# A change to a kernel

A Trainium2 kernel in raw Bass. Each change is traced through the code before it is run; then its result is given, and at the end why.

## The inputs

From the reference program:

~~~python
kernel_name = 'mk_recurrent_d1_jaxref_r8_0afde5'
~~~

The reference program's inputs, by name, type and shape:

~~~text
L0_attn_x: float32 [32, 256, 128]
L0_attn_ln1_w: float32 [128]
L0_attn_ln1_b: float32 [128]
L0_attn_ln2_w: float32 [128]
L0_attn_ln2_b: float32 [128]
L0_attn_time_decay: float32 [128]
L0_attn_time_first: float32 [128]
L0_attn_tmk: float32 [128]
L0_attn_tmv: float32 [128]
L0_attn_tmr: float32 [128]
L0_attn_att_kw: float32 [128, 128]
L0_attn_att_vw: float32 [128, 128]
L0_attn_att_rw: float32 [128, 128]
L0_attn_att_ow: float32 [128, 128]
L0_attn_f_tmk: float32 [128]
L0_attn_f_tmr: float32 [128]
L0_attn_f_kw: float32 [512, 128]
L0_attn_f_rw: float32 [128, 128]
L0_attn_f_vw: float32 [128, 512]
L0_ffn_gate_w: float32 [8, 128]
L0_ffn_shared_gate: float32 [256, 128]
L0_ffn_shared_up: float32 [256, 128]
L0_ffn_shared_down: float32 [128, 256]
L0_ffn_r_gate: float32 [8, 256, 128]
L0_ffn_r_up: float32 [8, 256, 128]
L0_ffn_r_down: float32 [8, 128, 256]
~~~

## The kernel

This version passes the check below. Parts that the changes do not touch are left out, as marked.

~~~python
import concourse.bass as bass
from concourse import mybir
from contextlib import ExitStack
BATCH, SEQ, CH = 32, 256, 128
TOKENS = BATCH * SEQ
P = 128
CHUNK = 512
BPC = CHUNK // SEQ
TPC = CHUNK // P
CHUNKS = TOKENS // CHUNK
TILES = TOKENS // P
FFN = 512
FQ = FFN // P
# ... lines 14 to 52 stand in the diff
    first, places = 8 * E_STEP + E_PLACE, 8 * (CHUNKS - 1 - E_STEP) - E_PLACE
    for slot in slots[:2]:
        put(first, *slot)
    slots = slots[2:]
    for n, slot in enumerate(slots):
        put(first + n * places // len(slots), *slot)
    for c in range(7):
        put(8 * (CHUNKS - 1) + 1 + c, "Z", c)
    for c in range(7, 15):
        put(8 * CHUNKS + c - 7, "Z", c)
    put(8 * CHUNKS + 8, "Z", 15)
    put(8 * CHUNKS + 9, "Z", 16)
    return steps
PLAN = plan()
def program(nc, x, vecs, cst, att_w, f_kw, f_vw, gate_w, sh_up, sh_dn, ex_w, out):
    f32, i32 = mybir.dt.float32, mybir.dt.int32
    ALU, ACT, AX = mybir.AluOpType, mybir.ActivationFunctionType, mybir.AxisListType
    xs_dram = nc.dram_tensor("tokens_by_expert", [XTILES * P, XROW], f32, kind="Internal").ap()
    routed_dram = nc.dram_tensor("routed_out", [TOKENS, CH], f32, kind="Internal").ap()
    ctx = ExitStack()
    with ctx:
        def sb(name, width, dt=f32):
            return ctx.enter_context(nc.sbuf_tensor(name, [P, width], dt))
        def sem(name):
            return ctx.enter_context(nc.semaphore(name))
        def bank(name):
            return ctx.enter_context(nc.psum_tensor(name, [P, CHUNK], f32))
        XN = sb("xn", TILES * XROW)
        XT = sb("xt", TOKENS)
        VEC = sb("vectors", 12)
        CST = sb("consts", NCST)
        ATT = sb("att", 5 * CH)
        FKW = sb("fkw", FFN)
        FVW = sb("fvw", FQ * CH)
        GW = sb("gw", EXPERTS)
        SUP = sb("sup", 2 * EF)
        SDN = sb("sdn", EQ * CH)
        PAD = sb("pad_row", XROW)
        R2 = sb("r2", TILES)
# ... lines 92 to 98 stand in the diff
        NM, NB, SD = (sb(n, TILES) for n in ("nm", "nb", "sd"))
        MX, POSF, SC = sb("mx", TILES), sb("posf", TILES), sb("sc", TILES)
        RT = sb("rt", 8 * EXPERTS)
        Z1, D1 = sb("z1", CHUNK), sb("d1", CHUNK)
        H1 = sb("h1", BPC * (SEQ + 1))
        XK, XV, XR = sb("xk", CHUNK), sb("xv", CHUNK), sb("xr", CHUNK)
# ... lines 105 to 107 left out
        DN, TV = sb("den_num", 2 * CHUNK), sb("tanh_d_and_value", 2 * CHUNK)
        (DEN, NUM), (TT, N2) = ((t[:, 0:CHUNK], t[:, CHUNK:2 * CHUNK]) for t in (DN, TV))
        DD, LQ = sb("dd", CHUNK), sb("lq", CHUNK)
        TR, RW = sb("tr", CHUNK), sb("rw", CHUNK)
        X2, Z2 = sb("x2", CHUNK), sb("z2", CHUNK)
        BS2, MV2, SM2 = sb("x2_bs", TPC * 6), sb("x2_mv", TPC * 2), sb("x2_sm", 3 * TPC)
        H2 = sb("h2", BPC * (SEQ + 1))
        D2, XK2, XR2 = sb("d2", CHUNK), sb("xk2", CHUNK), sb("xr2", CHUNK)
        TF, UU = sb("tf", CHUNK), D2
        RK = sb("rk", 2 * CHUNK)
        KK = sb("kk", FQ * CHUNK)
        TG = [sb(f"tg{q}", CHUNK) for q in range(EQ)]
        HS = [sb(f"hs{u}", EQ * CHUNK) for u in range(2)]
        XS = [sb(f"xs{u}", XROW) for u in range(NXS)]
        EW = [sb(f"ew{u}", EXW) for u in range(NEW)]
        XHS = sb("xh", NXH * (P + CH))
        XH = [XHS[:, u * (P + CH):(u + 1) * (P + CH)] for u in range(NXH)]
        CAND, OH, CUM = (XHS[:, k * TILES * EXPERTS:(k + 1) * TILES * EXPERTS] for k in range(3))
        PX = [sb(f"px{u}", EF) for u in range(2)]
        HX = [sb(f"hx{u}", EF) for u in range(NHX)]
        SH = [EW[c][:, 0:CHUNK] for c in range(HELD)]
        RR = [EW[u][:, 0:CHUNK] for u in range(4)]
        BK, BV = bank("bank_k"), bank("bank_v")
        FA, FB = bank("bank_fa"), bank("bank_fb")
        BO = bank("bank_out")
        RING = [bank(f"bank_ring{u}") for u in range(3)]
        GU, BX = RING[0:2], RING[2]
        s_w = sem("vectors_constants_router_loaded")
        s_wa = sem("attention_and_shared_weights_loaded")
        s_fill = sem("xs_dram_filled")
        s_pad = sem("pad_row_made")
        s_init = sem("constants_made")
# ... lines 140 to 146 stand in the diff
        s_r2 = sem("r2")
        s_w0, s_w1 = sem("decay_exp"), sem("decay_negated")
        s_lg, s_rt, s_oh, s_rm = sem("logits"), sem("routing_chain"), sem("routing_side_chain"), sem("routing_prefix")
        s_sc = sem("scores_made")
        s_sct = [sem(f"rows_of_chunk{c}_scattered") for c in range(CHUNKS)]
        s_held = sem("held_results_moved")
        s_z1, s_z1t, s_h1, s_d1, s_mix = sem("z1"), sem("z1_transposed"), sem("h1"), sem("d1"), sem("mixed")
# ... lines 154 to 156 left out
        s_ev, s_aa, s_bb, s_n2 = sem("ev"), sem("aa"), sem("bb"), sem("n2")
# ... lines 158 to 165 left out
        s_kv, s_u, s_s = sem("kv"), sem("u"), sem("s")
        s_sg, s_tg, s_su, s_hs = sem("sh_gate"), sem("sh_silu"), sem("sh_up"), sem("sh_h")
        s_sd, s_sh = sem("sh_down"), sem("sh_out")
        s_xs = [sem(f"xs_loaded{u}") for u in range(NXS)]
        s_ew = [sem(f"expert_weights_loaded{u}") for u in range(NEW)]
        s_xsc, s_bx, s_xh = sem("xs_scaled"), sem("x_transposed_and_down"), sem("xh_copied")
        s_gu, s_px, s_hx, s_dn = sem("gate_up"), sem("x_gated"), sem("x_h"), sem("x_down")
        s_yo = [sem(f"y_scattered{u}") for u in range(NXH)]
# ... lines 174 to 181 left out
        def tiles(ap):
            return ap.rearrange("p (j c) -> p j c", j=TPC)
# ... lines 184 to 191 left out
        def part(t, c, w):
            return t[:, c * w:(c + 1) * w]
        rows_of_xn = XN[:, :].rearrange("p (n c) -> p n c", c=XROW)
        def xn(c):
            return rows_of_xn[:, c * TPC:(c + 1) * TPC, 0:CH]
        def xn_tile(t):
# ... lines 198 to 211 stand in the diff
        def sent(n):
            return sum(1 for m in range(2, n) if m % NXH == n % NXH)
        def ring(k):
            return RING[k % 3]
        def transposed(eng, t):
            if t < 4:
                eng.wait_ge(s_bx, t + 1)
            else:
                eng.wait_ge(s_dn, t - 3)
        block = ctx.enter_context(nc.Block())
        def settle(eng):
            eng.sem_inc(s_settled, 1)
# ... lines 224 to 232 stand in the diff
            sp.dma_start(xs_dram.rearrange("(n p) c -> p n c", p=P),
                         PAD[:, :].unsqueeze(1).to_broadcast([P, XTILES, XROW])).then_inc(s_fill, 16)
            sp.dma_start(out[0:ADDED * CHUNK, :], x[0:ADDED * CHUNK, :]).then_inc(s_pre, 16)
            def load_rows(n):
                if n >= NXS:
                    m = n - NXS + 2
                    sp.wait_ge(s_yo[m % NXH], 16 * (sent(m) + 1))
                sp.dma_start(XS[n % NXS][:, :], xs_dram[n * P:(n + 1) * P, :]).then_inc(s_xs[n % NXS], 16)
            def load_weights(n):
                if n >= NEW:
                    sp.wait_ge(s_dn, n - NEW + 1)
                e = nc.sync.value_load(ET[0:1, n:n + 1], min_val=0, max_val=EXPERTS - 1)
                sp.dma_start(EW[n % NEW][:, :], ex_w[bass.ds(e * P, P), :]).then_inc(s_ew[n % NEW], 16)
            sp.wait_ge(s_rt, RT_DONE)
            sp.wait_ge(s_held, HELD)
            for n in range(NEW):
                load_weights(n)
            for c in range(CHUNKS):
                sp.wait_ge(s_sct[c], 16 * TPC)
            for n in range(NEW + AHEAD):
                load_rows(n)
            for n in range(NEW, XTILES):
                load_weights(n)
                if n + AHEAD < XTILES:
                    load_rows(n + AHEAD)
            def load_final_routed(c):
                if c >= 4:
                    sp.wait_ge(s_fy, c - 3)
                sp.dma_start(tiles(RR[c % 4]), rows(routed_dram, c)).then_inc(s_fr_in[c % 4], 16)
            def store(c):
                sp.wait_ge(s_fo, c - ADDED + 1)
                sp.dma_start(rows(out, c), xn(c)).then_inc(s_last, 16)
            sp.wait_ge(s_xn, CHUNKS)
            for c in range(ADDED, CHUNKS):
                sp.dma_start(tiles(XI[c % 4][:, :]), rows(x, c)).then_inc(s_fx[c % 4], 16)
            for u in range(NXH):
                sp.wait_ge(s_yo[u], 16 * sum(1 for m in range(2, XTILES + 2) if m % NXH == u))
            for c in range(CHUNKS):
                load_final_routed(c)
            for c in range(ADDED, CHUNKS):
                store(c)
            for u in range(4):
                sp.wait_ge(s_out[u], 16 * (ADDED // 4))
            sp.wait_ge(s_last, 16 * (CHUNKS - ADDED))
        @block.tensor
# ... lines 278 to 308 stand in the diff
            def z1_transpose(c):
                pe.wait_ge(s_z1, c + 1)
                if c > 0:
                    pe.wait_ge(s_d, c)
                for j in range(TPC):
                    last = nc.tensor.transpose(part(BK, j, P), part(Z1, j, P), ident)
# ... lines 315 to 321 stand in the diff
                    pe.wait_ge(s_n2, c)
                nc.tensor.matmul(BV[:, :], part(ATT, 1, CH), XV[:, :], start=True, stop=True).then_inc(s_v, 1)
            def receptance(c):
                pe.wait_ge(s_mix, 3 * c + 3)
                if c > 1:
# ... lines 327 to 341 stand in the diff
            def z2_transpose(c):
                pe.wait_ge(s_z2, TPC * c + TPC)
                for j in range(TPC):
                    last = nc.tensor.transpose(part(FB, j, P), part(Z2, j, P), ident)
                last.then_inc(s_z2t, 1)
            def ffn_receptance(c):
                pe.wait_ge(s_mix2, 2 * c + 1)
                for j in range(TPC):
                    last = nc.tensor.matmul(part(FB, j, CH), part(XR2, j, P), part(ATT, 4, CH), start=True, stop=True)
                last.then_inc(s_fr, 1)
            def ffn_key(c, q):
                if q == 0:
                    pe.wait_ge(s_mix2, 2 * c + 2)
                    pe.wait_ge(s_tr, min(c + 2, CHUNKS))
                elif q == 1:
                    pe.wait_ge(s_tf, c + 1)
                else:
                    pe.wait_ge(s_rk, 4 * c + q - 1)
                nc.tensor.matmul((FA, FB)[q % 2][:, :], part(FKW, q, P), XK2[:, :], start=True, stop=True)\
                  .then_inc(s_fk, 1)
# ... lines 362 to 370 stand in the diff
                    for j in range(TPC):
                        last = nc.tensor.matmul(part(BO, j, CH), KK[:, q * CHUNK + j * P:q * CHUNK + (j + 1) * P],
                                                part(FVW, q, CH), start=(q + j == 0), stop=(q + j == FQ + TPC - 2))
                last.then_inc(s_kv, 1)
            def shared_down(m):
                pe.wait_ge(s_hs, 2 * m + 2)
                b, h = ring(5 * (m + 1) + 2), HS[m % 2]
                for j in range(TPC):
                    for q in range(EQ):
                        last = nc.tensor.matmul(part(b, j, CH), h[:, q * CHUNK + j * P:q * CHUNK + (j + 1) * P],
                                                part(SDN, q, CH), start=(q == 0), stop=(q == EQ - 1))
                last.then_inc(s_sd, 1)
            def shared_part(m, q):
                if q == 0:
                    if m > 1:
                        pe.wait_ge(s_sh, m - 1)
                    pe.wait_ge(s_xt, m + 1)
                else:
                    pe.wait_ge(s_tg, 2 * m + 1)
                nc.tensor.matmul(ring(5 * m + 3 * q)[:, :], part(SUP, q, P), part(XT, m, CHUNK), start=True, stop=True)\
                  .then_inc(s_sg, 1)
                if q == 1:
                    pe.wait_ge(s_hs, 2 * m + 1)
                elif m > 0:
                    pe.wait_ge(s_tg, 2 * m)
                nc.tensor.matmul(ring(5 * m + 3 * q + 1)[:, :], part(SUP, EQ + q, P), part(XT, m, CHUNK),
                                 start=True, stop=True).then_inc(s_su, 1)
                if q == 0 and m > 0:
                    shared_down(m - 1)
            def expert_slot(n):
                if n == -2:
                    pe.wait_ge(s_hs, 2 * EARLY)
                    pe.wait_ge(s_sh, EARLY)
                    pe.wait_ge(s_rt, RT_PLACED)
                if 0 <= n < XTILES:
                    pe.wait_ge(s_xh, n + 1)
                    pe.wait_ge(s_ew[n % NEW], 16 * (n // NEW + 1))
                    if n >= 2:
                        pe.wait_ge(s_hx, n - 1)
                    w, xt = EW[n % NEW], XH[(n - 2) % NXH]
                    for q in range(2 * EQ):
                        last = nc.tensor.matmul(part(GU[n % 2], q, P), part(w, q, P), xt[:, 0:P],
                                                start=True, stop=True)
                    last.then_inc(s_gu, 1)
                if n > -2:
                    pe.wait_ge(s_xh, n + 2)
                if n + 2 < XTILES:
                    pe.wait_ge(s_xsc, n + 3)
                    last = nc.tensor.transpose(BX[:, 0:P], XS[(n + 2) % NXS][:, 0:CH], ident)
                    if n < 2:
                        last.then_inc(s_bx, 1)
                if n >= 2:
                    pe.wait_ge(s_hx, n - 1)
                    w, h = EW[(n - 2) % NEW], HX[(n - 2) % NHX]
                    for q in range(EQ):
                        last = nc.tensor.matmul(BX[:, P:P + CH], part(h, q, P), part(w, 2 * EQ + q, CH),
                                                start=(q == 0), stop=(q == EQ - 1))
                    last.then_inc(s_dn, 1)
            def final_sum(c):
                if c < CHUNKS:
# ... lines 431 to 434 left out
                    elif c == 0:
                        pe.wait_ge(s_hx, XTILES)
                        pe.wait_ge(s_xh, XTILES + 4)
                    nc.tensor.matmul(b[:, :], ident, RR[c % 4], start=True, stop=False)
                    nc.tensor.matmul(b[:, :], ident, part(XT, c, CHUNK), start=False, stop=True).then_inc(s_fy, 1)
            def fill(i, k):
                for kind, n, q in [(item + (0,))[:3] for item in PLAN[i][k]]:
                    if kind == "B":
# ... lines 443 to 449 stand in the diff
                    elif kind == "D":
                        shared_down(n)
                    elif kind == "E":
                        expert_slot(n)
                    elif kind == "Z":
                        final_sum(n)
            def step(i):
                C, P1 = 0 < i <= CHUNKS, i + 1 < CHUNKS
                if C:
# ... lines 459 to 461 left out
                fill(i, 0)
                fill(i, 1)
                fill(i, 2)
                fill(i, 3)
                fill(i, 4)
                if C:
                    z2_transpose(i - 1)
                fill(i, 5)
                fill(i, 6)
                if C:
                    ffn_receptance(i - 1)
                fill(i, 7)
                if C:
                    ffn_key(i - 1, 0)
                    ffn_key(i - 1, 1)
                if P1:
                    key_value(i + 1)
                if C:
                    ffn_key(i - 1, 2)
                    ffn_key(i - 1, 3)
                if P1:
                    receptance(i + 1)
                if C:
                    ffn_value(i - 1)
            pe.wait_ge(s_w, 16 * 3)
            first_transpose(0)
            z1_transpose(0)
            logits(0)
            pe.wait_ge(s_wa, 16 * 5)
# ... lines 491 to 506 stand in the diff
        def _(act):
            for dst, src, s in ((VEC[:, 0:NVEC], vecs, s_w), (CST[:, :], cst, s_w), (GW[:, :], gate_w, s_w),
                                (ATT[:, :], att_w, s_wa), (SUP[:, :], sh_up, s_wa), (SDN[:, :], sh_dn, s_wa),
                                (FKW[:, :], f_kw, s_wa), (FVW[:, :], f_vw, s_wa)):
                act.dma_start(dst, src).then_inc(s, 16)
            def first_xn(c):
# ... lines 513 to 519 stand in the diff
                act.wait_ge(s_xnt, c + 1)
                nc.scalar.activation(part(XT, c, CHUNK), first_bank(c)[:, :], ACT.Copy).then_inc(s_xt, 1)
            def scores():
                act.wait_ge(s_rt, RT_CHOSEN - 3)
                act.wait_ge(s_tok, 1)
# ... lines 525 to 529 left out
            def move_held(c):
                act.wait_ge(s_s, c + 1)
                act.wait_ge(s_sct[c], 16 * TPC)
                nc.scalar.activation(xn(c), tiles(SH[c]), ACT.Copy).then_inc(s_held, 1)
            def make_h1(c):
# ... lines 535 to 537 left out
                nc.scalar.activation(now(H1), batches(BK[:, :]), ACT.Identity, bias=vec(V_B1), scale=vec(V_G1))\
                  .then_inc(s_h1, 1)
# ... lines 540 to 549 left out
            def receptance(c):
                act.wait_ge(s_r, c + 1)
                if c > 0:
                    act.wait_ge(s_tn, c)
                nc.scalar.activation(TR[:, :], FA[:, :], ACT.Tanh, scale=0.5).then_inc(s_tr, 1)
# ... lines 555 to 561 left out
            def make_z2(c):
# ... lines 563 to 565 left out
                for j in range(TPC):
                    nc.scalar.activation(part(Z2, j, P), part(X2, j, P), ACT.Identity,
                                         bias=SM2[:, 2 * TPC + j:2 * TPC + j + 1],
                                         scale=SM2[:, TPC + j:TPC + j + 1]).then_inc(s_z2, 1)
            def make_h2(c):
# ... lines 571 to 573 left out
                nc.scalar.activation(now(H2), batches(FB[:, :]), ACT.Identity, bias=vec(V_B2), scale=vec(V_G2))\
                  .then_inc(s_h2, 1)
            def ffn_tanh(c):
                act.wait_ge(s_fr, c + 1)
                if c > 0:
                    act.wait_ge(s_u, c)
                nc.scalar.activation(TF[:, :], FB[:, :], ACT.Tanh, scale=0.5).then_inc(s_tf, 1)
            def ffn_relu(c, q):
# ... lines 582 to 584 left out
                nc.scalar.activation(part(RK, q % 2, CHUNK), (FA, FB)[q % 2][:, :], ACT.Relu).then_inc(s_rk, 1)
            def ffn_square(c, q):
# ... lines 587 to 589 left out
                nc.scalar.activation(part(KK, q, CHUNK), part(RK, q % 2, CHUNK), ACT.Square).then_inc(s_kk, 1)
            def shared_out(m):
                act.wait_ge(s_sd, m + 1)
                nc.scalar.activation(part(XT, m, CHUNK), ring(5 * (m + 1) + 2)[:, :], ACT.Copy).then_inc(s_sh, 1)
            def shared_part(m, q):
                act.wait_ge(s_sg, 2 * m + q + 1)
                if m > 0:
                    act.wait_ge(s_hs, 2 * m + q - 1)
                nc.scalar.activation(TG[q][:, :], ring(5 * m + 3 * q)[:, :], ACT.Silu).then_inc(s_tg, 1)
                if q == 0 and m > 0:
                    shared_out(m - 1)
            def scale_rows(n):
                act.wait_ge(s_xs[n % NXS], 16 * (n // NXS + 1))
                xs = XS[n % NXS]
                nc.scalar.activation(xs[:, 0:CH], xs[:, 0:CH], ACT.Identity, scale=xs[:, CH + 1:CH + 2])\
                  .then_inc(s_xsc, 1)
            def expert_slot(n):
# ... lines 607 to 614 left out
                if n >= 2 + NXH:
                    act.wait_ge(s_yo[n % NXH], 16 * sent(n))
                nc.scalar.activation(XH[n % NXH][:, a:b], BX[:, a:b], ACT.Copy).then_inc(s_xh, 1)
# ... lines 618 to 622 left out
            def final_part(c):
                if c < CHUNKS:
                    act.wait_ge(s_fy, c + 1)
                    nc.scalar.activation(part(XT, c, CHUNK), RING[c % 3][:, :], ACT.Silu).then_inc(s_fw, 1)
            def fill(i, k):
                for kind, n, q in [(item + (0,))[:3] for item in PLAN[i][k]]:
                    if kind == "B":
                        first_xn(n)
                    elif kind == "C":
                        first_xt(n)
                    elif kind == "S":
                        shared_part(n, q)
                    elif kind == "D":
                        shared_out(n)
                    elif kind == "E":
                        expert_slot(n)
                    elif kind == "Z":
                        final_part(n)
            def step(i):
                C, T, P1 = 0 < i <= CHUNKS, i < CHUNKS, i + 1 < CHUNKS
                fill(i, 0)
# ... lines 644 to 647 left out
                fill(i, 1)
                if C:
                    make_z2(i - 1)
                fill(i, 2)
                fill(i, 3)
                if T:
                    receptance(i)
                fill(i, 4)
                if C:
                    make_h2(i - 1)
                fill(i, 5)
                fill(i, 6)
                if C:
                    ffn_tanh(i - 1)
                fill(i, 7)
                if T:
                    nc.scalar.preload_act_table_set("natural_log_exp_and_others")
                if C:
# ... lines 666 to 668 left out
                if T:
                    inverse_of_den(i)
                if C:
                    ffn_relu(i - 1, 2)
                    ffn_relu(i - 1, 3)
# ... lines 674 to 684 stand in the diff
            act.wait_ge(s_w, 16 * 3)
            nc.scalar.activation(vec(V_W), vec(V_DECAY), ACT.Exp).then_inc(s_w0, 1)
            nc.scalar.preload_act_table_set("silu_and_others")
            first_xn(0)
            first_xt(0)
            act.wait_ge(s_init, 3)
            make_h1(0)
# ... lines 692 to 709 stand in the diff
        def _(pool):
            nc.gpsimd.memset(PAD[:, :], 0.0).then_inc(s_pad, 1)
            pool.wait_ge(s_pad, 1)
            nc.gpsimd.memset(PAD[:, CH:CH + 1].bitcast(i32), NOWHERE).then_inc(s_pad, 1)
            nc.gpsimd.memset(NH[:, :], -0.5).then_inc(s_init, 1)
            nc.gpsimd.memset(PP[:, :], NEG).then_inc(s_init, 1)
            for t in (H1, H2, E1, E2, EV, BA):
                last = nc.gpsimd.memset(t[:, :], 0.0)
            last.then_inc(s_init, 1)
# ... lines 719 to 743 left out
            def make_d1(c):
                pool.wait_ge(s_h1, c + 1)
                if c > 0:
                    pool.wait_ge(s_mix, 3 * c)
                nc.gpsimd.tensor_tensor(batches(D1[:, :]), now(H1), before(H1), ALU.subtract).then_inc(s_d1, 1)
# ... lines 749 to 773 left out
            def expert_slot(n):
                if n >= 2:
                    pool.wait_ge(s_xh, n + 3)
                    settle(pool)
                    nc.gpsimd.indirect_dma_start(
                        routed_dram, bass.IndirectOffsetOnAxis(ap=XS[(n - 2) % NXS][:, CH:CH + 1].bitcast(i32), axis=0),
                        XH[n % NXH][:, P:P + CH], None,
                        bounds_check=TOKENS - 1, oob_is_err=False).then_inc(s_yo[n % NXH], 16)
            def final_store(c):
                if 0 < c <= ADDED:
# ... lines 784 to 787 left out
                    nc.gpsimd.dma_start(rows(out, c - 1), xn(c - 1), accum_op=ALU.add).then_inc(s_out[(c - 1) % 4], 16)
            def fill(i, k):
                for kind, n, q in [(item + (0,))[:3] for item in PLAN[i][k]]:
                    if kind == "A":
                        first(n)
                    elif kind == "E":
                        expert_slot(n)
                    elif kind == "Z":
                        final_store(n)
            sending = iter(range(TILES))
            def scatter(count):
                for _, t in zip(range(count), sending):
                    scatter_rows(t)
            def step(i):
                C, T, P1 = 0 < i <= CHUNKS, i < CHUNKS, i + 1 < CHUNKS
                if C:
                    rstd_of_x2(i - 1)
                if P1:
# ... lines 806 to 839 stand in the diff
                    nc.vector.bn_aggr(part(MV, c * TPC + j, 2), part(BS[c % 2], j, 6)).then_inc(s_mv, 1)
            done = [0]
            def link(ins):
                done[0] += 1
                ins.then_inc(s_rt, 1)
                dve.wait_ge(s_rt, done[0])
            E, J = EXPERTS, TILES
            oh = OH[:, :].rearrange("p (e j) -> p e j", e=E)
            cum = CUM[:, :].rearrange("p (e j) -> p e j", e=E)
            rt = [part(RT, k, E) for k in range(8)]
# ... lines 850 to 860 stand in the diff
                                             ALU.mult))
                link(nc.vector.tensor_reduce(POSF[:, a:b], cand, AX.X, ALU.max))
# ... lines 863 to 869 stand in the diff
                link(nc.vector.tensor_copy(tot, cum[:, :, J - 1]))
            def routing_starts():
                dve.wait_ge(s_rm, 1)
                link(nc.vector.tensor_copy(before_me, BO[:, 0:E]))
                link(nc.vector.tensor_copy(counts, BO[:, E:2 * E]))
                link(nc.vector.tensor_tensor(cmp, counts.unsqueeze(2).to_broadcast([P, E, J]),
                                             CST[:, K_CAP:K_CAP + J].unsqueeze(1).to_broadcast([P, E, J]), ALU.is_gt))
                link(nc.vector.tensor_reduce(tiles_of, cmp, AX.X, ALU.add))
                link(nc.vector.tensor_tensor_scan(upto, CST[:, K_ONE:K_ONE + E], tiles_of, 0.0, ALU.mult, ALU.add))
# ... lines 879 to 881 left out
            def routing_rows():
                link(nc.vector.tensor_tensor(cum, cum, base.unsqueeze(2).to_broadcast([P, E, J]), ALU.add))
                link(nc.vector.tensor_tensor(cum, cum, oh, ALU.mult))
                link(nc.vector.tensor_reduce(POSF[:, :], CUM[:, :].rearrange("p (e j) -> p j e", e=E), AX.X, ALU.add))
                link(nc.vector.tensor_copy(POS[:, :], POSF[:, :]))
                X = 72
                last = CAND[0:1, 0:X * (E - 1)].rearrange("p (n e) -> p n e", e=E - 1)
# ... lines 889 to 902 stand in the diff
            def make_z1(c):
                dve.wait_ge(s_r2, c + 1)
                dve.wait_ge(s_xn, c + 1)
                if c > 0:
                    dve.wait_ge(s_z1t, c)
                nc.vector.tensor_tensor(tiles(Z1[:, :]), xn(c), per_tile(part(R2, c, TPC)), ALU.mult)\
# ... lines 909 to 916 left out
            def running_max(c):
                dve.wait_ge(s_k, c + 1)
                for b in range(BPC):
                    o = b * (SEQ + 1) + 1
                    nc.vector.tensor_tensor_scan(PP[:, o:o + SEQ], vec(V_W).to_broadcast([P, SEQ]),
                                                 part(BK, b, SEQ), NEG, ALU.add, ALU.max).then_inc(s_pp, 1)
            def differences(c):
# ... lines 924 to 926 left out
                nc.vector.tensor_tensor(now(E2), batches(BK[:, :]), now(PP), ALU.subtract).then_inc(s_b, 1)
# ... lines 928 to 931 left out
                nc.vector.scalar_tensor_tensor(batches(DD[:, :]), before(PP), vec(V_FIRST), batches(BK[:, :]),
                                               ALU.subtract, ALU.subtract).then_inc(s_d, 1)
            def wkv_b(c):
                dve.wait_ge(s_e2, c + 1)
                dve.wait_ge(s_v, c + 1)
                nc.vector.tensor_tensor(now(EV), now(E2), batches(BV[:, :]), ALU.mult).then_inc(s_ev, 1)
                dve.wait_ge(s_e1, c + 1)
                nc.vector.tensor_tensor_scan(BB, E1[:, :], E2[:, :], 0.0, ALU.mult, ALU.add).then_inc(s_bb, 1)
            def wkv_a(c):
# ... lines 941 to 943 left out
                nc.vector.scalar_tensor_tensor(N2, TT, 1.0, BV[:, :], ALU.subtract, ALU.mult).then_inc(s_n2, 1)
            def den_and_num(c):
# ... lines 946 to 954 left out
                dve.wait_ge(s_n2, c + 1)
# ... lines 956 to 961 left out
            def make_x2(c):
# ... lines 963 to 966 left out
                nc.vector.tensor_tensor(tiles(X2[:, :]), tiles(FB[:, :]), xn(c), ALU.add).then_inc(s_x2, 1)
                dve.wait_ge(s_x2, c + 1)
                for j in range(TPC):
                    nc.vector.bn_stats(part(BS2, j, 6), part(X2, j, P)).then_inc(s_bn2, 1)
# ... lines 971 to 984 left out
            def ffn_square(c, q):
# ... lines 986 to 988 left out
                rk = part(RK, 1, CHUNK)
                nc.vector.tensor_tensor(part(KK, q, CHUNK), rk, rk, ALU.mult).then_inc(s_kd, 1)
            def make_s(c):
                dve.wait_ge(s_kv, c + 1)
                dve.wait_ge(s_tf, c + 1)
                nc.vector.scalar_tensor_tensor(UU[:, :], TF[:, :], 1.0, BO[:, :], ALU.add, ALU.mult).then_inc(s_u, 1)
                dve.wait_ge(s_u, c + 1)
                if c >= HELD:
                    dve.wait_ge(s_sct[c], 16 * TPC)
                dst = xn(c) if c >= HELD else tiles(SH[c])
                nc.vector.scalar_tensor_tensor(dst, tiles(UU[:, :]), 0.5, tiles(X2[:, :]), ALU.mult, ALU.add)\
                  .then_inc(s_s, 1)
            def shared_part(m, q):
                dve.wait_ge(s_tg, 2 * m + q + 1)
                dve.wait_ge(s_su, 2 * m + q + 1)
                if q == 0 and m > 1:
                    dve.wait_ge(s_sd, m - 1)
                nc.vector.tensor_tensor(part(HS[m % 2], q, CHUNK), TG[q][:, :], ring(5 * m + 3 * q + 1)[:, :], ALU.mult)\
                  .then_inc(s_hs, 1)
            def expert_slot(n):
                if 0 <= n < XTILES:
                    dve.wait_ge(s_px, n + 1)
                    if n >= NHX:
                        dve.wait_ge(s_dn, n - NHX + 1)
                    nc.vector.tensor_tensor(HX[n % NHX][:, :], PX[n % 2][:, :], GU[n % 2][:, EF:2 * EF], ALU.mult)\
                      .then_inc(s_hx, 1)
            def final_part(c):
                if c > 0:
                    dve.wait_ge(s_fw, c)
                    dve.wait_ge(s_s, c)
                    if c == 1:
                        dve.wait_ge(s_held, HELD)
                    nc.vector.tensor_tensor(xn(c - 1), tiles(part(XT, c - 1, CHUNK)), xn(c - 1), ALU.mult)\
                      .then_inc(s_fv, 1)
                if c > ADDED:
# ... lines 1024 to 1026 left out
                    nc.vector.tensor_tensor(xn(c - 1), xn(c - 1), tiles(XI[u][:, :]), ALU.add).then_inc(s_fo, 1)
            def fill(i, k):
                for kind, n, q in [(item + (0,))[:3] for item in PLAN[i][k]]:
                    if kind == "A":
                        first_stats(n)
                    elif kind == "R":
                        routing(n)
                    elif kind == "S":
                        shared_part(n, q)
                    elif kind == "E":
                        expert_slot(n)
                    elif kind == "Z":
                        final_part(n)
            def step(i):
                C, T, P1 = 0 < i <= CHUNKS, i < CHUNKS, i + 1 < CHUNKS
                if C:
                    make_x2(i - 1)
                fill(i, 0)
                if T:
                    wkv_b(i)
                fill(i, 1)
                if T:
                    wkv_a(i)
                fill(i, 2)
                if T:
                    den_and_num(i)
                fill(i, 3)
                if P1:
                    time_mixes(i + 1)
                fill(i, 4)
                if C:
                    channel_mixes(i - 1)
                fill(i, 5)
                if T:
                    make_tn(i)
                fill(i, 6)
                if i + 2 < CHUNKS:
                    make_z1(i + 2)
                fill(i, 7)
                if C:
# ... lines 1067 to 1069 left out
                if C:
# ... lines 1071 to 1073 left out
                if C:
                    make_s(i - 1)
            first_stats(0)
            dve.wait_ge(s_w, 16 * 3)
            dve.wait_ge(s_w0, 1)
            nc.vector.tensor_scalar(vec(V_W), vec(V_W), -1.0, None, ALU.mult).then_inc(s_w1, 1)
            dve.wait_ge(s_w1, 1)
            dve.wait_ge(s_init, 3)
# ... lines 1082 to 1096 stand in the diff
    import numpy as np
    c = np.zeros((P, NCST), np.float32)
    p = np.arange(P)
    c[:, K_ID:K_ID + P] = np.eye(P)
    c[:, K_TRI:K_TRI + P] = p[:, None] < p[None, :]
    c[:, K_ONE:K_ONE + P] = 1.0
    c[:, K_E8:K_E8 + EXPERTS] = EXPERTS - np.arange(EXPERTS)
# ... lines 1104 to 1107 left out
def kernel(**inputs):
# ... lines 1109 to 1115 left out
    arrays = {
# ... lines 1117 to 1125 left out
        "ex_w": np.concatenate([
            a["ffn_r_gate"].transpose(0, 2, 1), a["ffn_r_up"].transpose(0, 2, 1),
            a["ffn_r_down"].transpose(0, 2, 1).reshape(EXPERTS, EQ, P, CH).transpose(0, 2, 1, 3)
            .reshape(EXPERTS, P, EQ * CH)], 2).reshape(EXPERTS * P, EXW),
# ... lines 1130 to 1132 left out
    args = {k: nc.dram_tensor(k, v.shape, mybir.dt.from_np(v.dtype), kind="ExternalInput").ap()
            for k, v in arrays.items()}
    args["out"] = nc.dram_tensor("out", (TOKENS, CH), mybir.dt.float32, kind="ExternalOutput").ap()
# ... lines 1136 to 1138 left out
~~~

## The check

Each version is built for the chip and then run in the instruction-level simulator with its race detector on. The run must end, and the outputs must be finite and agree with the reference within bounds. A version can fail by a data race, a semaphore race, a deadlock, NaN or inf, wrong values, a read of memory that it has not written, or a refusal by the build. The simulator fills memory that was never written with NaN and refuses most reads of bytes that still belong to an earlier tile.

## Change 1, to the kernel above

~~~diff
--- before.py
+++ after.py
@@ -14,39 +14,45 @@
 EXPERTS = 8
 EF = 256
 EQ = EF // P
-GROUP = 4
-GT = GROUP * TPC
 XTILES = TILES + EXPERTS - 1
 XROW = CH + 4
 EXW = 2 * EF + EQ * CH
 NOWHERE = 1 << 20
 EPS = 1e-5
 NEG = -1e38
-NXS, NEW, NXH, NHX, AHEAD = 12, 5, 8, 3, 4
+NXI, NXS, NEW, NXH, NHX, AHEAD = 6, 12, 5, 8, 3, 4
 (V_G1, V_B1, V_G2, V_B2, V_DECAY, V_FIRST, V_TMK, V_TMV, V_TMR, V_FTMK, V_FTMR, V_W) = range(12)
 NVEC = 11
 K_ID, K_TRI, K_ONE, K_E8, K_CAP, K_TILE, K_TOK = 0, 128, 256, 384, 392, 456, 536
 NCST = K_TOK + TILES
-FIRST = 4
+SETS = ((0, 2), (2, 5), (5, 9), (9, 13), (13, 16))
 EARLY = 16
-E_STEP, E_PLACE = 7, 0
-HELD = 3
+E_STEP, E_PLACE = 7, 4
+HELD = 4
 ADDED = 12
 def plan():
     steps = [[[] for _ in range(8)] for _ in range(CHUNKS + 2)]
     def put(place, *item):
         steps[place // 8][place % 8].append(item)
-    for c in range(FIRST, CHUNKS):
-        step, k = 8 * (c // 4 - 1), c % 4
-        for kind, place in (("A", k // 2), ("B", 2 + k), ("C", 3 + k)):
-            put(step + place, kind, c)
-    for part, place in enumerate((1, 7, 15, 23, 25, 27, 29)):
-        put(place, "R", part)
+    for s, (a, b) in enumerate(SETS):
+        step = 8 * (s - 1)
+        for k, c in enumerate(range(a, b) if s > 0 else ()):
+            if c >= 4:
+                put(step + k // 2, "A", c)
+            put(step + 3 + k, "B", c)
+            if k > 0:
+                put(step + 3 + k, "C", c - 1)
+        if s > 0:
+            put(step + 3 + b - a, "C", b - 1)
+        put(step + 7 if s > 0 else 1, "R", s)
+    for part, place in enumerate((32, 33, 35)):
+        put(place, "R", len(SETS) + part)
     shared = [("S", m, q) for m in range(CHUNKS) for q in range(2)] + [("D", CHUNKS - 1)]
-    del shared[:4]
+    del shared[:2]
     for i in range(E_STEP):
-        for k in ((1, 4, 7) if i < 3 else (0, 2, 4, 5, 6)):
-            put(8 * i + k, *shared.pop(0))
+        for k in ((0, 1, 7) if i == 0 else (0, 1, 2) if i < 4 else (0, 1, 2, 4, 5, 6)):
+            if shared:
+                put(8 * i + k, *shared.pop(0))
     for k, item in enumerate(shared):
         put(8 * E_STEP + k, *item)
     slots = [("E", n) for n in range(-2, XTILES + 2)]
@@ -92,7 +98,7 @@
         POS = sb("pos", TILES, i32)
         ET = sb("expert_of_tile", 80, i32)
         NH = sb("minus_half", TILES)
-        XI = [sb(f"xi{u}", CHUNK) for u in range(4)]
+        XI = [sb(f"xi{u}", CHUNK) for u in range(NXI)]
         BS = [sb(f"bs{u}", TPC * 6) for u in range(2)]
         MV = sb("mv", TILES * 2)
         VE, RS = sb("ve", 2 * TILES), sb("rs", 2 * TILES)
@@ -140,7 +146,7 @@
         s_tok = sem("token_numbers_written")
         s_half = sem("output_weights_halved")
         s_settled = sem("settled")
-        s_xi = [sem(f"x_loaded{u}") for u in range(4)]
+        s_xi = [sem(f"x_loaded{u}") for u in range(NXI)]
         s_bn, s_mv, s_nm, s_ve = sem("x_partial_stats"), sem("x_stats"), sem("x_minus_mean"), sem("x_var_eps")
         s_rs, s_nb, s_ve2, s_std = sem("x_rstd"), sem("x_minus_mean_rstd"), sem("xn_var_eps"), sem("x_std")
         s_xn, s_xnt, s_xt = sem("xn_made"), sem("xn_transposed"), sem("xt_made")
@@ -198,14 +204,17 @@
             return XN[:, t * XROW:t * XROW + CH]
         def halves(t, c):
             return t[:, 2 * c * TPC:(2 * c + 1) * TPC], t[:, (2 * c + 1) * TPC:2 * (c + 1) * TPC]
+        def set_of(c):
+            return [s for s, (a, b) in enumerate(SETS) if a <= c < b][0]
         def first_bank(c):
-            return (BV, FA, FB, FB)[c] if c < FIRST else (BK, BV)[c % 2]
+            s = set_of(c)
+            return (BV, FB)[c] if s == 0 else (BK, BV)[(c - SETS[s][0]) % 2]
         def stats(t, a, b):
             v = t[:, 2 * a:2 * b].rearrange("p (j s) -> p s j", s=2)
             return v[:, 0, :], v[:, 1, :]
         def rows(dram, c):
             return dram[c * CHUNK:(c + 1) * CHUNK, :].rearrange("(j p) c -> p j c", p=P)
-        RT_CHOSEN = 4 * (CHUNKS // GROUP)
+        RT_CHOSEN = 4 * len(SETS)
         RT_COUNTED = RT_CHOSEN + EXPERTS + 1
         RT_PLACED = RT_COUNTED + 12
         RT_DONE = RT_PLACED + 2
@@ -224,9 +233,9 @@
         @block.sync
         def _(sp):
             def load_x(c):
-                if c >= 4:
-                    sp.wait_ge(s_xn, c - 3)
-                sp.dma_start(tiles(XI[c % 4][:, :]), rows(x, c)).then_inc(s_xi[c % 4], 16)
+                if c >= NXI:
+                    sp.wait_ge(s_xn, c - NXI + 1)
+                sp.dma_start(tiles(XI[c % NXI][:, :]), rows(x, c)).then_inc(s_xi[c % NXI], 16)
             for c in range(CHUNKS):
                 load_x(c)
             sp.wait_ge(s_pad, 2)
@@ -278,31 +287,33 @@
         def _(pe):
             def first_transpose(c):
                 pe.wait_ge(s_xn, c + 1)
-                if c == FIRST - 1:
-                    pe.wait_ge(s_xt, c)
-                elif c >= FIRST and c % 4 == 0:
-                    pe.wait_ge(s_h1, c // 4 + 1)
-                elif c >= FIRST and c % 4 == 1:
-                    pe.wait_ge(s_n2, c // 4)
-                elif c >= FIRST:
+                s = set_of(c)
+                k = c - SETS[s][0]
+                if s > 0 and k == 0:
+                    pe.wait_ge(s_h1, s + 1)
+                elif s > 0 and k == 1:
+                    pe.wait_ge(s_n2, s)
+                elif s > 0:
                     pe.wait_ge(s_xt, c - 1)
                 for j in range(TPC):
                     last = nc.tensor.transpose(part(first_bank(c), j, P), xn_tile(c * TPC + j), ident)
                 last.then_inc(s_xnt, 1)
             def logits(c):
                 pe.wait_ge(s_xt, c + 1)
-                if c >= FIRST and c % 4 == 0:
-                    pe.wait_ge(s_rt, c - 2)
-                    if c > 8:
-                        pe.wait_ge(s_u, c // 4 - 2)
+                s = set_of(c)
+                a = SETS[s][0]
+                if s > 0 and c == a:
+                    pe.wait_ge(s_rt, 4 * (s - 1) + 2)
+                    if s > 2:
+                        pe.wait_ge(s_u, s - 2)
                 for j in range(TPC):
                     t = c * TPC + j
-                    last = nc.tensor.matmul(part(BO, t % GT, EXPERTS), part(XT, t, P), GW[:, :],
+                    last = nc.tensor.matmul(part(BO, t - a * TPC, EXPERTS), part(XT, t, P), GW[:, :],
                                             start=True, stop=True)
                 last.then_inc(s_lg, 1)
             def routing_prefix():
                 pe.wait_ge(s_rt, RT_COUNTED)
-                pe.wait_ge(s_u, 2)
+                pe.wait_ge(s_u, 3)
                 nc.tensor.matmul(BO[:, 0:EXPERTS], CST[:, K_TRI:K_TRI + P], RT[:, 0:EXPERTS], start=True, stop=True)
                 nc.tensor.matmul(BO[:, EXPERTS:2 * EXPERTS], CST[:, K_ONE:K_ONE + P], RT[:, 0:EXPERTS],
                                  start=True, stop=True).then_inc(s_rm, 1)
@@ -315,7 +326,7 @@
                 last.then_inc(s_z1t, 1)
             def key_value(c):
                 pe.wait_ge(s_mix, 3 * c + 1)
-                pe.wait_ge(s_xt, min(4 * c + 4, CHUNKS) if c > 0 else 1)
+                pe.wait_ge(s_xt, SETS[c][1] if 0 < c < len(SETS) else CHUNKS if c > 0 else 1)
                 nc.tensor.matmul(BK[:, :], part(ATT, 0, CH), XK[:, :], start=True, stop=True).then_inc(s_k, 1)
                 pe.wait_ge(s_mix, 3 * c + 2)
                 if c > 0:
@@ -327,15 +338,13 @@
                     pe.wait_ge(s_rk, 4 * c - 5)
                 elif c > 0:
                     pe.wait_ge(s_tr, c)
-                else:
-                    pe.wait_ge(s_xt, 2)
                 nc.tensor.matmul(FA[:, :], part(ATT, 2, CH), XR[:, :], start=True, stop=True).then_inc(s_r, 1)
             def attention_out(c):
                 pe.wait_ge(s_rw, c + 1)
                 if c > 0:
                     pe.wait_ge(s_rk, 4 * c)
                 else:
-                    pe.wait_ge(s_xt, FIRST)
+                    pe.wait_ge(s_xt, 2)
                 for j in range(TPC):
                     last = nc.tensor.matmul(part(FB, j, CH), part(RW, j, P), part(ATT, 3, CH), start=True, stop=True)
                 last.then_inc(s_att, 1)
@@ -362,9 +371,9 @@
             def ffn_value(c):
                 if c > 0:
                     pe.wait_ge(s_u, c)
-                if c < 2:
+                if c + 2 < len(SETS):
                     pe.wait_ge(s_rt, 4 * c + 10)
-                elif c == 2:
+                elif c + 2 == len(SETS):
                     pe.wait_ge(s_rt, RT_COUNTED + 2)
                 for q in range(FQ):
                     pe.wait_ge((s_kk, s_kd)[q % 2], 2 * c + 1 + q // 2)
@@ -443,7 +452,7 @@
                         first_transpose(n)
                     elif kind == "C":
                         logits(n)
-                    elif kind == "R" and n == 5:
+                    elif kind == "R" and n == len(SETS) + 1:
                         routing_prefix()
                     elif kind == "S":
                         shared_part(n, q)
@@ -491,16 +500,10 @@
             pe.wait_ge(s_half, 1)
             shared_part(0, 0)
             first_transpose(1)
+            key_value(0)
+            logits(1)
+            receptance(0)
             shared_part(0, 1)
-            logits(1)
-            first_transpose(2)
-            shared_part(1, 0)
-            key_value(0)
-            logits(2)
-            first_transpose(3)
-            receptance(0)
-            shared_part(1, 1)
-            logits(3)
             for i in range(CHUNKS + 2):
                 step(i)
         @block.scalar
@@ -513,7 +516,7 @@
                 act.wait_ge(s_nb, c + 1)
                 for j in range(TPC):
                     t = c * TPC + j
-                    last = nc.scalar.activation(xn_tile(t), part(XI[c % 4], j, P), ACT.Identity,
+                    last = nc.scalar.activation(xn_tile(t), part(XI[c % NXI], j, P), ACT.Identity,
                                                 bias=NB[:, t:t + 1], scale=part(RS, 2 * c * TPC + j, 1))
                 last.then_inc(s_xn, 1)
             def first_xt(c):
@@ -674,11 +677,11 @@
                     ffn_square(i - 1, 2)
                 if P1:
                     decays(i + 1)
-                if i == 2:
+                if i == 3:
                     scores()
                 if T:
                     nc.scalar.preload_act_table_set("silu_and_others")
-                if i == 5:
+                if i == 6:
                     for c in range(HELD):
                         move_held(c)
             nc.scalar.preload_act_table_set("natural_log_exp_and_others")
@@ -692,18 +695,12 @@
             first_xn(1)
             act.wait_ge(s_wa, 16 * 5)
             nc.scalar.activation(part(ATT, 3, CH), part(ATT, 3, CH), ACT.Copy, scale=0.5).then_inc(s_half, 1)
+            shared_part(0, 0)
             first_xt(1)
-            first_xn(2)
-            shared_part(0, 0)
-            shared_part(0, 1)
-            first_xt(2)
-            first_xn(3)
-            shared_part(1, 0)
-            first_xt(3)
-            shared_part(1, 1)
             nc.scalar.preload_act_table_set("natural_log_exp_and_others")
             decays(0)
             nc.scalar.preload_act_table_set("silu_and_others")
+            shared_part(0, 1)
             for i in range(CHUNKS + 2):
                 step(i)
         @block.gpsimd
@@ -806,34 +803,33 @@
                     make_d1(i + 1)
                 for k in range(4):
                     fill(i, k)
-                if 3 < i < E_STEP:
-                    scatter(20)
-                for k in range(4, 8):
-                    fill(i, k)
-                if i == 3:
+                if i == 4:
                     pool.wait_ge(s_fill, 16)
                     pool.wait_ge(s_rt, RT_PLACED)
                     pool.wait_ge(s_sc, 3)
                     pool.wait_ge(s_tok, 1)
-                    scatter(6)
+                if 4 <= i <= E_STEP:
+                    scatter((10, 22, 22, 10)[i - 4])
+                for k in range(4, 8):
+                    fill(i, k)
                 if T:
                     make_rw(i)
             first(0)
             token_numbers()
             first(1)
+            make_d1(0)
             first(2)
-            make_d1(0)
             first(3)
             for i in range(CHUNKS + 2):
                 step(i)
         @block.vector
         def _(dve):
             def first_stats(c):
-                dve.wait_ge(s_xi[c % 4], 16 * (c // 4 + 1))
+                dve.wait_ge(s_xi[c % NXI], 16 * (c // NXI + 1))
                 if c > 1:
                     dve.wait_ge(s_mv, TPC * (c - 1))
                 for j in range(TPC):
-                    nc.vector.bn_stats(part(BS[c % 2], j, 6), part(XI[c % 4], j, P)).then_inc(s_bn, 1)
+                    nc.vector.bn_stats(part(BS[c % 2], j, 6), part(XI[c % NXI], j, P)).then_inc(s_bn, 1)
                 dve.wait_ge(s_bn, TPC * c + TPC)
                 settle(dve)
                 for j in range(TPC):
@@ -850,11 +846,12 @@
             tot, before_me, counts, tiles_of, upto, base = rt[0], rt[1], rt[2], rt[3], rt[4], rt[5]
             cmp = CAND[:, :].rearrange("p (e k) -> p e k", e=E)
             def routing_choice(g):
-                a, b = g * GT, (g + 1) * GT
-                lg = part(BO, 0, GT * E).rearrange("p (j e) -> p j e", e=E)
-                cand = part(CAND, g, GT * E).rearrange("p (j e) -> p j e", e=E)
+                a, b = (n * TPC for n in SETS[g])
+                GT = b - a
+                lg = BO[:, 0:(b - a) * E].rearrange("p (j e) -> p j e", e=E)
+                cand = CAND[:, a * E:b * E].rearrange("p (j e) -> p j e", e=E)
                 oh_je = OH[:, :].rearrange("p (e j) -> p j e", e=E)[:, a:b, :]
-                dve.wait_ge(s_lg, GROUP * (g + 1))
+                dve.wait_ge(s_lg, SETS[g][1])
                 link(nc.vector.tensor_reduce(MX[:, a:b], lg, AX.X, ALU.max))
                 link(nc.vector.tensor_tensor(cand, lg, MX[:, a:b].unsqueeze(2).to_broadcast([P, GT, E]), ALU.is_equal))
                 link(nc.vector.tensor_tensor(cand, cand, CST[:, K_E8:K_E8 + E].unsqueeze(1).to_broadcast([P, GT, E]),
@@ -863,7 +860,7 @@
                 nc.vector.tensor_tensor(oh_je, cand, POSF[:, a:b].unsqueeze(2).to_broadcast([P, GT, E]), ALU.is_equal)\
                   .then_inc(s_oh, 1)
             def routing_counts():
-                dve.wait_ge(s_oh, CHUNKS // GROUP)
+                dve.wait_ge(s_oh, len(SETS))
                 for e in range(E):
                     link(nc.vector.tensor_tensor_scan(cum[:, e, :], CST[:, K_ONE:K_ONE + J], oh[:, e, :], 0.0,
                                                       ALU.mult, ALU.add))
@@ -889,14 +886,14 @@
                 link(nc.vector.tensor_tensor(last, CST[0:1, K_TILE:K_TILE + X].unsqueeze(2).to_broadcast([1, X, E - 1]),
                                              upto[0:1, 0:E - 1].unsqueeze(1).to_broadcast([1, X, E - 1]), ALU.is_ge))
                 nc.vector.tensor_reduce(CUM[0:1, 0:X], last, AX.X, ALU.add).then_inc(s_oh, 1)
-                dve.wait_ge(s_oh, CHUNKS // GROUP + 1)
+                dve.wait_ge(s_oh, len(SETS) + 1)
                 link(nc.vector.tensor_copy(ET[0:1, 0:X], CUM[0:1, 0:X]))
             def routing(n):
-                if n < CHUNKS // GROUP:
+                if n < len(SETS):
                     routing_choice(n)
-                elif n == 4:
+                elif n == len(SETS):
                     routing_counts()
-                elif n == 5:
+                elif n == len(SETS) + 1:
                     routing_starts()
                 else:
                     routing_rows()
@@ -1082,15 +1079,13 @@
             first_stats(1)
             make_z1(0)
             first_stats(2)
-            first_stats(3)
             time_mixes(0)
             shared_part(0, 0)
-            shared_part(0, 1)
+            first_stats(3)
             make_z1(1)
             running_max(0)
             differences(0)
-            shared_part(1, 0)
-            shared_part(1, 1)
+            shared_part(0, 1)
             for i in range(CHUNKS + 2):
                 step(i)
 def constants():
~~~

### Trace

1. Hunks in order.
 - Constants and plan: `SETS` replaces groups of four, `NXI=6`, `HELD=4`, `E_PLACE=4`; A, B, C, R and S places move.
 - Buffers: `XI` grows from 4 to 6, and `s_xi` likewise.
 - `first_bank`: chunk 1 goes to FB, and FA is dropped. `RT_CHOSEN` becomes 20.
 - SP: `load_x` uses modulo 6.
 - PE: new waits in `first_transpose`, `logits`, `routing_prefix`, `key_value`, `receptance`, `attention_out`, `ffn_value`; new prologue.
 - ACT: XI index, `scores` at step 3, `move_held` at step 6, prologue.
 - Pool: scatters of 10, 22, 22, 10; prologue order.
 - DVE: XI index, routing over sets of unequal size, prologue.

2. Space. XI adds 2 x 512 x 4 = 4096 bytes per partition.
 - XN 33792, XT 32768, constants and weights from VEC to PAD 12736, XI 12288: 91584.
 - Z1/D1 4096, H1 2056, XK/XV/XR 6144, DN/TV 8192, DD/LQ/TR/RW 8192, X2/Z2 4096, H2 2056, D2/XK2/XR2 6144, TF 2048, RK 4096, KK 8192: 146896.
 - TG 4096, HS 8192, XS 6336, EW 15360, XHS 8192, PX 2048, HX 3072: 194192.
 - Small tiles are about 4784: 198976.
 - PP, E1, E2, EV and a double-width BA are declared in the omitted lines 105 to 107. By their use they are about 12336, giving about 211312.
 The Trainium skill (SBUF) puts the usable part at about 208 KiB, which is 212992. The sum fits by under 2 KiB, with the hidden declarations as the residual risk.

3. Plan by hand. Place = 8 x step + slot.
 - Set 0: R0 at 1.
 - Set 1: A4 at 1; B2, B3, B4 at 3, 4, 5; C2, C3, C4 at 4, 5, 6; R1 at 7.
 - Set 2: A5 to A8 at 8, 8, 9, 9; B at 11 to 14; C at 12 to 15; R2 at 15.
 - Set 4: A at 24, 24, 25; B at 27 to 29; C at 28 to 30; R4 at 31.
 - R5, R6, R7 are at 32, 33, 35.
 - Shared: 32 S + 1 D, minus 2, leaves 31 items for 3 + 9 + 18 = 30 places. D15 lands at 56.
 - E begins at 60. The last goes to 60 + 72*60//73 = 119, before Z at 121.
 All indices are in range.

4. XI ring. `sp.wait_ge(s_xn, c - NXI + 1)`: load 6 waits for xn(0), and load 15 waits for s_xn 10. A8 at place 9 needs load 8, thus xn(2) from B2 at 3. A15 at 25 needs xn(9) from B9 at 19. No cycle. Does `first_stats` still read a slot then? xn(c) follows the statistics of c through s_nb. The final `XI[c % 4]` loads wait for `s_xn, CHUNKS`. Closed.

5. Banks BK and BV. Set s runs in step s-1. For k=0, `pe.wait_ge(s_h1, s + 1)` means h1(s) has read BK. For k=1, `s_n2, s` means chunk s-1 has left BV. For k≥2, `s_xt, c - 1` covers chunk c-2, the last user of that bank. Then `key_value(s)` waits for `SETS[s][1]` copies, so both banks are free. For chunks from 5 on it waits for 16. Closed.

6. FA and FB. Is the removed `else` of `receptance` missed? FA no longer holds any transpose, so receptance(0) is its first writer. FB holds chunk 1 only, and attention_out(0) waits `s_xt, 2`. key_value(0) waits `s_xt, 1`, which frees BV of chunk 0. Closed by these waits.

7. BO. Its largest set is 16 tiles x 8 = 128 columns.
 - Set 1 logits wait s_rt 2, the second link of R0, the last reader of lg.
 - Set 2 waits 6. Set 3 waits 10 and s_u 1, since ffn_value(0) ran in step 1. Set 4 waits 14 and s_u 2.
 - ffn_value(0), (1), (2) wait 10, 14, 18: the second links of sets 2, 3, 4.
 - The prefix, in step 4, follows ffn_value(2) and waits s_u 3 and s_rt 29. ffn_value(3) waits 31, after both BO copies.
 Each change of owner is ordered.

8. Counts. Each choice has four links, so `RT_CHOSEN` = 20. `routing_counts` adds 8 + 1, reaching 29. `scores` waits 17, the MX link of set 4. s_oh waits 5 and 6 match the five sets. The slice `CAND[:, a * E:b * E]` tiles the 512 columns without gaps. The local GT replaces the deleted global.

9. Prologue cycles.
 - PE: shared(0,0), transpose(1), key_value(0), logits(1), receptance(0), shared(0,1).
 - ACT: xn(1), weight halving, shared(0,0), xt(1), decays(0), shared(0,1).
 - DVE: time_mixes(0), shared(0,0), statistics(3), z1(1), running_max, differences, shared(0,1).
 - Pool: d1(0) after first(1).
 key_value(0) needs time_mixes(0), which needs d1(0), which needs h1(0), already earlier on ACT. PE shared(0,1) waits s_tg 1 and s_hs 1, both earlier on their queues. decays(0) is followed by the silu table load before the next Silu. No cycle among printed waits; the body of `decays` is left out.

10. Step 0. S(1,0) at place 0 waits s_xt 2, made in the prologue. Gate goes to ring 2 and up to ring 0 after `s_tg, 2`; shared_down(0) goes to ring 1 after `s_hs, 2`. R0 waits s_lg 2, also from the prologue. make_z1(2), after slot 6, needs xn(2) from place 3. Closed.

11. XT reuse. Does shared_out(m) overwrite XT before logits(m)? shared_down(m) sits in S(m+1,0). S(2,0) is at 7 with logits(1) in the prologue; S(3,0) at 9 after C2 at 4; S(5,0) at 18 after C4 at 6 and C5 at 12; S(6,0) at 25 after C6 at 13. Matmuls complete in program order (the Trainium skill, TensorE), so s_sd covers the logits.

12. Scatter and HELD.
 - Counts 10 + 22 + 22 + 10 = 64. Step 4 waits RT_PLACED from R7 at (4,3), in front of Pool's slot 4; DVE needs no later Pool result to get there.
 - make_s(3), in step 4, writes SH[3], needing no scatter. make_s(4), in step 5, waits `s_sct[4]`: tiles 16 to 19, inside step 5's rows 10 to 31, which Pool issues before make_rw(5). make_s(6) in step 7 needs tiles 24 to 27, also sent.
 - move_held at step 6 waits s_s 4 and chunks 0 to 3, tiles 0 to 15, sent by step 5.
 - SP loads EW only after `s_held, HELD` = 4, so SH[3] in EW[3] is not overwritten early. The first expert slot, at step 7, gets its rows after Pool's last 10, issued before slot 4.
 Closed.

13. Weighing. No fault stands in the printed code. The riskiest new access is BO under unequal sets, closed by `pe.wait_ge(s_u, s - 2)` and `pe.wait_ge(s_rt, 4 * c + 10)`. Residual risks are the tight SBUF total and hidden waits. The forecast is a pass.

Verdict before the run: it passes the check (chance of passing: 83 in 100).

### Result

The version passed the check.

## Why change 1 passed

A near version deadlocked:

~~~text
DeadlockException: Deadlock detected!
simulate(): machine quiescent with 40 timeline(s) still parked — deadlock:
  Core 0: ACT waits for PE, PE waits for ACT.
  Core 0: ACT is stuck at I-3982 (EventSemaphore, just before kernel.py:601): sh_gate (Sem198) is 4 and must be >= 5. PE I-1554 (Matmult, kernel.py:399) would add 1, but PE is stuck at it; 27 more instructions would add to it.
  Core 0: PE is stuck at I-1554 (Matmult, kernel.py:399): xt_ma
~~~

From that version to this one:

~~~diff
--- before.py
+++ after.py
@@ -51,5 +51,5 @@
     del shared[:2]
     for i in range(E_STEP):
-        for k in ((0, 1, 2) if i < 4 else (0, 1, 2, 4, 5, 6)):
+        for k in ((0, 1, 7) if i == 0 else (0, 1, 2) if i < 4 else (0, 1, 2, 4, 5, 6)):
             if shared:
                 put(8 * i + k, *shared.pop(0))
~~~

It holds because S(2,0) stands behind C2 in step 0. For q = 0, PE's `shared_part` holds `pe.wait_ge(s_xt, m + 1)` before its matmul, so S(2,0) needs `s_xt` 3. Set 1 starts at step 0 and puts B2 at place 3 and C2 at place 4; only C2 runs ACT's `first_xt(2)`, which makes `s_xt` 3.

The line that keeps it right is `for k in ((0, 1, 7) if i == 0`: S(1,0) goes to 0, S(1,1) to 1, S(2,0) to 7. The later S(m,0) items also follow their C: S(3,0) at 9 after C3 at 5, S(5,0) at 18 after C5 at 12, S(6,0) at 25 after C6 at 13.

The near version used `(0, 1, 2)` in step 0 too, so S(2,0) stood at place 2. PE waited there for `s_xt` 3. ACT, at the same place, waited in `act.wait_ge(s_sg, 2 * m + q + 1)` for 5 and could not reach C2. PE could not reach B2's transpose either. The message shows this: `sh_gate` is 4 and must be >= 5, PE I-1554 would add 1, and its cut text "xt_ma" fits `xt_made`. Four gate matmuls had run: two for m=0, two for m=1; 27 of 32 remained after I-1554.

The deciding rule comes from the code: each engine meets the plan's places in order.

On a chip. No chip run of this version is shown, and a pass in the simulator leaves that open.

The trace in hindsight. The forecast was right. There is a slip in step 1, which lists `receptance` under new waits although the diff only removes its `pe.wait_ge(s_xt, 2)`. Recounted: 31 shared items against 30 places, C2 at 4, S(2,0) at 7, 64 scatters, `RT_COUNTED` 29 and 211312 bytes. Step 10 tested the `s_xt` wait of S(1,0) only. Step 11 listed S(2,0) at 7 but asked whether XT is overwritten too early, so the wait of S(2,0) for C2 was never closed, though step 11 held both places. Step 13 named BO as the riskiest access; the near run broke at the place of S(2,0). Step 2 rested on a guess about lines 105 to 107, and step 9 on the unseen body of `decays`. The pass settles that the space and the hidden waits suffice in the simulator.

To carry over. When a static plan moves work that several engines meet in the same order, check for each item that the item producing its input stands earlier in the plan, at an earlier place or ahead of it at the same place; here S(m,0) must come after the C that makes `s_xt` m + 1.
